# Ordering of the Pool engine's start-up and mid-kernel fills of the halo, pad and constant buffers

A Trainium2 kernel in raw Bass, reviewed for correctness before it was run.

## The reference

~~~python
import numpy as np
import jax
import jax.numpy as jnp
def _softmax(x, axis=-1):
    return jax.nn.softmax(x, axis=axis)
def _gelu(x):
    return jax.nn.gelu(x, approximate=True)
def _silu(x):
    return jax.nn.silu(x)
def _sigmoid(x):
    return jax.nn.sigmoid(x)
def _layernorm(x, axis=-1, eps=1e-05):
    m = jnp.mean(x, axis=axis, keepdims=True)
    v = jnp.var(x, axis=axis, keepdims=True)
    return (x - m) / jnp.sqrt(v + eps)
def _scatter_add(tgt, idx, src, axis=0):
    return tgt.at[idx].add(src)
def _segment_sum(src, seg, n):
    return jax.ops.segment_sum(src, seg, n)
kernel_name = 'mk_conv_preact_d4_conv_nchw8_r4_8d78a8'
def setup_inputs(seed: int=0):
    np.random.seed(seed)
    _w = jnp.asarray
    def _rec_inputs():
        import jax
        import jax.numpy as jnp
        _gk = jax.random.key(seed)
        x = -0.0001546 + 1 * jax.random.normal(jax.random.fold_in(_gk, 1), (4, 8, 256, 256), jnp.float32)
        return x
    x = _rec_inputs()
    def _L0_conv_setup():
        import jax, jax.numpy as jnp
        import numpy as np
        key = jax.random.key(seed)
        k1, k2, k3 = jax.random.split(key, 3)
        x = jax.random.normal(k1, (16, 8, 256, 256), dtype=jnp.float32)
        weight = jax.random.normal(k2, (8, 8, 3, 3), dtype=jnp.float32) * 0.1
        bias = jax.random.normal(k3, (8,), dtype=jnp.float32) * 0.1
        return {'x': x, 'weight': weight, 'bias': bias}
    _L0_conv_all = _L0_conv_setup()
    _L0_conv_in = {k: v for k, v in _L0_conv_all.items() if k in ('weight', 'bias')}
    del _L0_conv_all
    def _L1_conv_setup():
        import jax, jax.numpy as jnp
        import numpy as np
        key = jax.random.key(seed)
        k1, k2, k3 = jax.random.split(key, 3)
        x = jax.random.normal(k1, (16, 8, 256, 256), dtype=jnp.float32)
        weight = jax.random.normal(k2, (8, 8, 3, 3), dtype=jnp.float32) * 0.1
        bias = jax.random.normal(k3, (8,), dtype=jnp.float32) * 0.1
        return {'x': x, 'weight': weight, 'bias': bias}
    _L1_conv_all = _L1_conv_setup()
    _L1_conv_in = {k: v for k, v in _L1_conv_all.items() if k in ('weight', 'bias')}
    del _L1_conv_all
    def _L2_conv_setup():
        import jax, jax.numpy as jnp
        import numpy as np
        B, E, N, D, F = (2, 8, 256, 256, 1024)
        key = jax.random.key(seed)
        k_x, k_w1, k_w2 = jax.random.split(key, 3)
        x = jax.random.normal(k_x, (B, E, N, D), dtype=jnp.float32)
        w1 = jax.random.normal(k_w1, (E, D, F), dtype=jnp.float32) * (1.0 / np.sqrt(D))
        b1 = jnp.zeros((E, F), dtype=jnp.float32)
        w2 = jax.random.normal(k_w2, (E, F, D), dtype=jnp.float32) * (1.0 / np.sqrt(F))
        b2 = jnp.zeros((E, D), dtype=jnp.float32)
        return {'x': x, 'w1': w1, 'b1': b1, 'w2': w2, 'b2': b2}
    _L2_conv_all = _L2_conv_setup()
    _L2_conv_in = {k: v for k, v in _L2_conv_all.items() if k in ('w1', 'b1', 'w2', 'b2')}
    del _L2_conv_all
    def _L3_conv_setup():
        import jax, jax.numpy as jnp
        import numpy as np
        key = jax.random.key(seed)
        k1, k2, k3 = jax.random.split(key, 3)
        x = jax.random.normal(k1, (16, 8, 256, 256), dtype=jnp.float32)
        weight = jax.random.normal(k2, (8, 8, 3, 3), dtype=jnp.float32) * 0.1
        bias = jax.random.normal(k3, (8,), dtype=jnp.float32) * 0.1
        return {'x': x, 'weight': weight, 'bias': bias}
    _L3_conv_all = _L3_conv_setup()
    _L3_conv_in = {k: v for k, v in _L3_conv_all.items() if k in ('weight', 'bias')}
    del _L3_conv_all
    return {'x': x, 'L0_conv_weight': _L0_conv_in['weight'], 'L0_conv_bias': _L0_conv_in['bias'], 'L1_conv_weight': _L1_conv_in['weight'], 'L1_conv_bias': _L1_conv_in['bias'], 'L2_conv_w1': _L2_conv_in['w1'], 'L2_conv_b1': _L2_conv_in['b1'], 'L2_conv_w2': _L2_conv_in['w2'], 'L2_conv_b2': _L2_conv_in['b2'], 'L3_conv_weight': _L3_conv_in['weight'], 'L3_conv_bias': _L3_conv_in['bias']}
def reference(x, L0_conv_weight, L0_conv_bias, L1_conv_weight, L1_conv_bias, L2_conv_w1, L2_conv_b1, L2_conv_w2, L2_conv_b2, L3_conv_weight, L3_conv_bias):
    import jax
    import jax.numpy as jnp
    def _L0_conv_ref(x, weight, bias):
        import jax, jax.numpy as jnp
        import numpy as np
        out = jax.lax.conv_general_dilated(x, weight, window_strides=(1, 1), padding=((1, 1), (1, 1)), dimension_numbers=('NCHW', 'OIHW', 'NCHW'))
        return out + bias[None, :, None, None]
    def _L1_conv_ref(x, weight, bias):
        import jax, jax.numpy as jnp
        import numpy as np
        out = jax.lax.conv_general_dilated(x, weight, window_strides=(1, 1), padding=((1, 1), (1, 1)), dimension_numbers=('NCHW', 'OIHW', 'NCHW'))
        return out + bias[None, :, None, None]
    def _L2_conv_ref(x, w1, b1, w2, b2):
        import jax, jax.numpy as jnp
        import numpy as np
        B, E, N, D, F = (2, 8, 256, 256, 1024)
        h = jnp.einsum('bend,edf->benf', x, w1) + b1[None, :, None, :]
        h = jax.nn.gelu(h, approximate=False)
        out = jnp.einsum('benf,efd->bend', h, w2) + b2[None, :, None, :]
        return out
    def _L3_conv_ref(x, weight, bias):
        import jax, jax.numpy as jnp
        import numpy as np
        out = jax.lax.conv_general_dilated(x, weight, window_strides=(1, 1), padding=((1, 1), (1, 1)), dimension_numbers=('NCHW', 'OIHW', 'NCHW'))
        return out + bias[None, :, None, None]
    def _gn(v, G=4, eps=1e-05):
        B_, C_, H_, W_ = v.shape
        g = v.reshape(B_, G, C_ // G, H_, W_)
        m = jnp.mean(g, axis=(2, 3, 4), keepdims=True)
        s = jnp.var(g, axis=(2, 3, 4), keepdims=True)
        return ((g - m) / jnp.sqrt(s + eps)).reshape(v.shape)
    def _ln_c(v, eps=1e-06):
        m = jnp.mean(v, axis=1, keepdims=True)
        s = jnp.var(v, axis=1, keepdims=True)
        return (v - m) / jnp.sqrt(s + eps)
    def _ln_t(v, eps=1e-05):
        m = jnp.mean(v, axis=-1, keepdims=True)
        s = jnp.var(v, axis=-1, keepdims=True)
        return (v - m) / jnp.sqrt(s + eps)
    def _to_tokens(v):
        B_, C_, H_, W_ = v.shape
        return v.reshape(B_, C_, H_ * W_).transpose(0, 2, 1)
    def _from_tokens(t, like):
        B_, C_, H_, W_ = like.shape
        return t.transpose(0, 2, 1).reshape(B_, C_, H_, W_)
    x = x + _L0_conv_ref(_gn(x), L0_conv_weight, L0_conv_bias)
    x = x + _L1_conv_ref(_gn(x), L1_conv_weight, L1_conv_bias)
    x = x + _L2_conv_ref(_gn(x), L2_conv_w1, L2_conv_b1, L2_conv_w2, L2_conv_b2)
    x = x + _L3_conv_ref(_gn(x), L3_conv_weight, L3_conv_bias)
    return x
_drawn_inputs = setup_inputs
def setup_inputs(seed=0):
    import zlib
    import numpy as np
    out = dict(_drawn_inputs(seed))
    spreads = {'L2_conv_b1': (0.0, 0.284), 'L2_conv_b2': (0.0, 0.1)}
    factors = {}
    for name, (base, spread) in spreads.items():
        noise = np.random.default_rng([zlib.crc32(name.encode()), seed]).standard_normal(out[name].shape)
        drawn = base * np.exp(spread * noise) if base else spread * noise
        out[name] = jnp.asarray(drawn.astype(out[name].dtype))
    for name, factor in factors.items():
        out[name] = (out[name] * factor).astype(out[name].dtype)
    return out
~~~

## The kernel before

This version failed with a data race:

~~~text
RaceCondition: Serialization hazard (Pool instruction with Q7 core 2 writing SBUF partitions 32-47 then Pool instruction with Q7 core 0 writing SBUF partitions 32-47): the earlier instruction is Pool instruction #5 and engine Pool is only synchronized with Pool instructions through #4 when the current instruction issues; two Q7 cores both reading, or both writing, the same 16 SBUF partitions at the same time can corrupt data and hang the Pool engine (seen on trn2 hardware). Make the Pool engine wait for the earlier instruction's completion before it issues the current one.
Earlier instruction:
I-398 :  PL Memset out=[dt.float32@RS_72_set+2:[[8, 128], [1, 1]]] mode=Const constant=3204448256  update:S[half_ok]++1
Current instruction:
I-399 :  PL Memset out=[dt.uint32@HALO0_54_set+133120:[[4160, 17], [1, 2080]]] mode=Const constant=1409307648  update:S[ones_ok]++1
~~~

Parts that the change does not touch are left out, as marked.

~~~python
from contextlib import ExitStack
import concourse.bass as bass
from concourse import mybir
ALU = mybir.AluOpType
ACT = mybir.ActivationFunctionType
F32 = mybir.dt.float32
F16 = mybir.dt.float16
U32 = mybir.dt.uint32
ds = bass.ds
P = 128
NB, NC, NH, NW = 4, 8, 256, 256
R = 8
W2 = 2
HALF_P = NC * R
NT = NH // R
NJ = NW // W2
IMG = NT * NJ
CH = 512
NCH = IMG // CH
TC = CH // NJ
NPR = NCH // 2
PITCH = NJ + 2
GROUP = 2 * R * W2
EPS = 1e-5
NE, NF = 8, 1024
FT = NF // P
DH = W2
NPAIR = NB // 2
TT = 2 * NT
XS, WS, HS = 64.0, 256.0, 16.0
HK = 48
KH = HK + 1
SIDE, EDGE, CWN = P, P + HALF_P, P + 2 * HALF_P
RING = 5
G_RING = 4
G2_BANK, TR_BANK, STAT_BANK = 4, 6, 5
L3_BANKS = (1, 2, 3, 0, 4)
WARM_UP = 8
RSTD_STEPS = 3
HALO_HALF = 128
SPLIT = NCH // 2
PRODUCTS = ((0, 0), (1, 0), (0, 1))
# ... lines 43 to 46 left out
PIECES = [(g, i, n) for g in range(12) for i, n in pieces(g)]
PIECE_OF = {(g, i + k): m for m, (g, i, n) in enumerate(PIECES) for k in range(n)}
FIRST_PIECE = {g: PIECE_OF[g, 0] for g in range(12)}
ORDER = [("c", g, i) for g in range(8) for i in range(NCH)]
ORDER += [("y", b, i) for b in range(2) for i in range(NCH)]
for _g in range(8, 12):
    for _k in range(NPR):
        if _g < 10:
            ORDER += [("y", _g - 6, 2 * _k), ("y", _g - 6, 2 * _k + 1)]
        if (_g, _k) != (8, 0):
            _q = NCH * _g + 2 * _k - 2
            ORDER += [("c", _q // NCH, _q % NCH), ("c", _q // NCH, _q % NCH + 1)]
ORDER += [("c", 11, NCH - 2), ("c", 11, NCH - 1)]
X_NEW_AT = {k: n + 1 for n, k in enumerate(ORDER)}
PREPARED = {(g, k): (NCH * (g - 6) + 2 * k, NCH * (g - 6) + 2 * k + 1)
            for g in (6, 7) for k in range(NPR)}
def stat_of_step(g):
    return g if g < 8 else g + 4
def image_of_step(g):
    return g % 4
def bass_program(nc, x, consts, cw, w1, w2, out):
    ctx = ExitStack()
    def at(name, offset, shape, dt):
        return nc.alloc_sbuf_tensor_at(name, shape, dt, offset=offset)
    def sem(name):
        return nc.alloc_semaphore(name)
    base = (nc.sbuf_base + 31) // 32 * 32
    X_OFF = base
    XY_OFF = X_OFF + NB * IMG * 4
    XN_OFF = XY_OFF + NB * IMG * 4
    XN_SLOT = 2 * NT * PITCH * 2
    HALO_OFF = XN_OFF + 2 * XN_SLOT
    CW_OFF = HALO_OFF + 2 * XN_SLOT
    SCR_OFF = CW_OFF + 3 * 2 * CWN * 2
    C_OFF = SCR_OFF + 2 * 2 * CH * 4
    X = at("X", X_OFF, [P, NB * IMG], F32)
    XT = at("XT", XY_OFF, [P, NPAIR, TT, DH, NC, 2, R], F16)
    YT = at("YT", XY_OFF, [P, NPAIR, TT, DH, NC, R], F32)
    XN = [at(f"XN{s}", XN_OFF + s * XN_SLOT, [P, 2, NT, PITCH], F16) for s in range(2)]
    HALO = [at(f"HALO{s}", HALO_OFF + s * XN_SLOT, [P, 2, NT, PITCH], F16) for s in range(2)]
    HID = [at(f"HID{p}", XN_OFF + p * XN_SLOT, [P, 2, FT, CH], F16) for p in range(NPAIR)]
    W1F = at("W1F", HALO_OFF, [P, DH * NF], F32)
    W1S = at("W1S", HALO_OFF + DH * NF * 4, [P, 2, DH * NF], F16)
    W2F = at("W2F", HALO_OFF + XN_SLOT, [P, FT * NW], F32)
    W2S = at("W2S", HALO_OFF + XN_SLOT + FT * NW * 4, [P, 2, FT * NW], F16)
    PRE = at("PRE", XY_OFF + 3 * IMG * 4, [P, NCH, CH], F32)
    PRE3 = at("PRE3", XN_OFF + XN_SLOT, [P, NCH, CH], F32)
    CWF = at("CWF", XY_OFF, [P, 3, CWN], F32)
    CWT = at("CWT", CW_OFF, [P, 2, 3, CWN], F16)
    SCR = at("SCR", SCR_OFF, [P, 2, 2 * CH], F32)
    o = C_OFF
    CONST = at("CONST", o, [P, 2 * P + (FT + DH) * NE], F32); o += (2 * P + (FT + DH) * NE) * 4
    ST = at("ST", o, [P, 4, NCH, 6], F32); o += 4 * NCH * 6 * 4
    MV = at("MV", o, [P, 16, 2], F32); o += 16 * 2 * 4
    SM = at("SM", o, [P, 16, 5], F32); o += 16 * 5 * 4
    SC = at("SC", o, [P, 16, 2], F32); o += 16 * 2 * 4
    RS = at("RS", o, [P, 8], F32); o += 32
    assert o <= nc.sbuf_usable_end, (o, nc.sbuf_usable_end)
    IDF, GRP, BT = CONST[:, 0:P], CONST[:, P:2 * P], CONST[:, 2 * P:]
    HALF = RS[:, 2:3]
    PS = nc.alloc_psum_tensor("PS", [P, 8 * CH], F32)
    def bank(k, p0=0, p1=P):
        if isinstance(k, int):
            return PS[p0:p1, k * CH:(k + 1) * CH]
        return PS[p0:p1, ds(k * CH, CH)]
    def conv_bank(q):
        return q % RING if q < 8 * NCH else L3_BANKS[(q - 8 * NCH) % RING]
    def stat_psum(n, col):
        k = 0 if n == 12 else STAT_BANK
        return PS[:, k * CH + col:k * CH + col + 1]
    def pre(m):
        return PRE[:, m % NCH] if m < 3 * NCH else PRE3[:, m % NCH]
    def xt_part(m, part):
        b, j = m // NCH, m % NCH
        tt = (b % 2) * NT + j * TC
        return XT[:, b // 2, tt:tt + TC, :, :, part, :].rearrange("p t h c r -> p (t h c) r")
    def tr_bank(m):
        return bank(TR_BANK + m % 2).rearrange("p (k r) -> p k r", r=R)
    def yt_part(e, p, dh):
        if isinstance(e, int):
            return YT[:, p, :, dh, e, :]
        return YT[:, p, :, dh, ds(e, 1), :].rearrange("p t e r -> p t (e r)")
    def x_chunk(b, i, n=1):
        return X[:, b * IMG + i * CH:b * IMG + (i + n) * CH]
    x0_in = [sem(f"x0_in{k}") for k in range(4)]
    x1_in = [sem(f"x1_in{k}") for k in range(2)]
    x2_in, x3_in = sem("x2_in"), sem("x3_in")
    cst_in, cw_in = sem("cst_in"), sem("cw_in")
    ones_in = sem("ones_in")
    halo_a = [sem(f"halo_a{s}") for s in range(2)]
    halo_b = [sem(f"halo_b{s}") for s in range(2)]
    w1_in, w2_in = sem("w1_in"), sem("w2_in")
    out_done = sem("out_done")
    half_ok = sem("half_ok")
    pads_ok = [sem(f"pads_ok{s}") for s in range(2)]
    ones_ok = sem("ones_ok")
    zero_ok = [sem(f"zero_ok{s}") for s in range(2)]
    cw_hi, cw_ok = sem("cw_hi"), sem("cw_ok")
    bn_ok = sem("bn_ok")
    mv_ok = sem("mv_ok")
    mean_mm = sem("mean_mm")
    dev_ok = sem("dev_ok")
    spread_ok = sem("spread_ok")
    var_mm = sem("var_mm")
    var_ok = sem("var_ok")
    rstd_ok = sem("rstd_ok")
    norm_ok = sem("norm_ok")
    xn_ok = sem("xn_ok")
    hi_ok = sem("hi_ok")
    lo_ok = sem("lo_ok")
    side_mm = sem("side_mm")
    conv_mm = sem("conv_mm")
    x_new = sem("x_new")
    pre_ok = sem("pre_ok")
    pre_mm = sem("pre_mm")
    xt_hi = sem("xt_hi")
    xt_lo = sem("xt_lo")
    w1_hi, w1_ok = sem("w1_hi"), sem("w1_ok")
    w2_hi, w2_ok = sem("w2_hi"), sem("w2_ok")
    g1_mm = sem("g1_mm")
    gelu_ok = sem("gelu_ok")
    hid_hi, hid_ok = sem("hid_hi"), sem("hid_ok")
    g2_mm = sem("g2_mm")
    yt_ok = sem("yt_ok")
    ty_mm = sem("ty_mm")
    block = ctx.enter_context(nc.Block())
    @block.sync
    def _(sp):
        def load_image(b, t0, t1, signal):
            sp.dma_start(X[:, b * IMG + t0 * NJ:b * IMG + t1 * NJ], x[b][:, t0 * NJ:t1 * NJ]
                         ).then_inc(signal, 16)
        def store_image(b, t0, t1):
            sp.dma_start(out[b][:, t0 * NJ:t1 * NJ], X[:, b * IMG + t0 * NJ:b * IMG + t1 * NJ]
                         ).then_inc(out_done, 16)
        for k in range(4):
            load_image(0, k * NT // 4, (k + 1) * NT // 4, x0_in[k])
        for k in range(2):
            load_image(1, k * NT // 2, (k + 1) * NT // 2, x1_in[k])
        load_image(2, 0, NT, x2_in)
        def shifted_rows(s, rows, p0, p1, by, t0, nt, shift, signal):
            run = (nt - 1) * PITCH + NJ
            src = XN[s][p0:p1:R].rearrange("p k t j -> p k (t j)")
            dst = HALO[s][rows:rows + (p1 - p0 + R - 1) // R].rearrange("p k t j -> p k (t j)")
            f = (t0 + by) * PITCH + 1 + shift
            sp.dma_start(dst[:, :, t0 * PITCH:t0 * PITCH + run], src[:, :, f:f + run]
                         ).then_inc(signal, 16)
        def halo_part(s, t0, t1, signal):
            for below in range(2):
                row = 0 if below else R - 1
                u0, u1 = (t0, min(t1, NT - 1)) if below else (max(t0, 1), t1)
                by = 1 if below else -1
                for half in range(2):
                    to = half * HALF_P
                    shifted_rows(s, to + 16 * below, row, P, by, u0, u1 - u0, 0, signal)
                    w = 1 - half
                    shifted_rows(s, to + 32 + 8 * below, w * HALF_P + row, (w + 1) * HALF_P,
                                 by, u0, u1 - u0, -1 if w == 1 else 1, signal)
        def halos(g):
            s = g % 2
            if g >= 2:
                sp.wait_ge(conv_mm, NCH * (g - 1))
            sp.wait_ge(pads_ok[s], 1 if g < 8 else 2)
            sp.wait_ge(zero_ok[s], 2 if g < 8 else 4)
            sp.wait_ge(lo_ok, PIECE_OF[g, SPLIT] + 1)
            halo_part(s, 0, NT // 2, halo_a[s])
            sp.wait_ge(lo_ok, PIECE_OF[g, NCH - 1] + 1)
            halo_part(s, NT // 2, NT, halo_b[s])
        def copy_ones():
            for p0 in (HK, HALF_P + HK):
                sp.dma_start(HALO[1][p0:p0 + 1, 0], HALO[0][p0:p0 + 1, 0]).then_inc(ones_in, 16)
        def load_w1(e):
            if e > 0:
                sp.wait_ge(w1_ok, e)
            sp.dma_start(W1F[:], w1[e]).then_inc(w1_in, 16)
        def load_w2(e):
            if e > 0:
                sp.wait_ge(w2_ok, e)
            sp.dma_start(W2F[:], w2[e]).then_inc(w2_in, 16)
        for g in range(8):
            halos(g)
            if g == 0:
                load_image(3, 0, NT, x3_in)
                sp.wait_ge(ones_ok, 2)
                copy_ones()
        sp.wait_ge(conv_mm, NCH * 7)
        load_w1(0)
        sp.wait_ge(conv_mm, NCH * 8)
        load_w2(0)
        for e in range(1, NE):
            load_w1(e)
            load_w2(e)
        sp.wait_ge(ones_ok, 4)
        sp.wait_ge(g2_mm, 4 * NE)
        copy_ones()
        for g in range(8, 12):
            halos(g)
            if g >= 9:
                sp.wait_ge(x_new, X_NEW_AT["c", g - 1, NCH - 1])
                store_image(g - 9, 0, NT)
        for i in range(NCH):
            sp.wait_ge(x_new, X_NEW_AT["c", 11, i])
            store_image(NB - 1, TC * i, TC * (i + 1))
        sp.wait_ge(out_done, 16 * (NB - 1 + NCH))
    ONES_BITS = 0x54005400
    @block.gpsimd
    def _(pool):
        def set_ones():
            for p0 in (32, HALF_P + 32):
                rows = HALO[0][p0:p0 + KH - 32, 0].rearrange("p t j -> p (t j)")
                pool.memset(rows.bitcast(U32), ONES_BITS).then_inc(ones_ok, 1)
        def zero_halo(s):
            for p0 in (0, HALF_P):
                pool.memset(HALO[s][p0:p0 + HK, :, 0:NT:NT - 1], 0.0).then_inc(zero_ok[s], 1)
        def zero_pads(s):
            pool.memset(XN[s][:, :, :, 0:PITCH:PITCH - 1], 0.0).then_inc(pads_ok[s], 1)
        def scale_and_bias(n):
            pool.wait_ge(var_ok, 2 * (n + 1))
            r0, t = RS[:, 0:1], RS[:, 1:2]
            pool.tensor_tensor(r0, SM[:, n, 2:3], HALF, ALU.pow).then_inc(rstd_ok, 1)
            pool.wait_ge(rstd_ok, RSTD_STEPS * n + 1)
            pool.tensor_scalar(t, r0, r0, SM[:, n, 4:5], ALU.mult, ALU.mult).then_inc(rstd_ok, 1)
            pool.wait_ge(rstd_ok, RSTD_STEPS * n + 2)
            pool.tensor_scalar(SC[:, n, 0:1], t, 1.5 * XS, r0, ALU.add, ALU.mult
                               ).then_inc(rstd_ok, 1)
            pool.wait_ge(rstd_ok, RSTD_STEPS * n + 3)
            pool.tensor_tensor(SC[:, n, 1:2], SM[:, n, 3:4], SC[:, n, 0:1], ALU.mult
                               ).then_inc(norm_ok, 1)
        def low_part(m):
            g, i, n = PIECES[m]
            pool.wait_ge(xn_ok, m + 1)
            pool.wait_ge(hi_ok, m + 1)
            rows = slice(i * TC, (i + n) * TC)
            pool.tensor_tensor(XN[g % 2][:, 1, rows, 1:NJ + 1],
                               SCR[:, m % 2, 0:n * CH].rearrange("p (t j) -> p t j", j=NJ),
                               XN[g % 2][:, 0, rows, 1:NJ + 1], ALU.subtract).then_inc(lo_ok, 1)
        def low_parts(g):
            for k in range(len(pieces(g))):
                low_part(FIRST_PIECE[g] + k)
        def pre_chunk(m):
            b, j = m // NCH, m % NCH
            if m == 0:
                pool.wait_ge(cw_ok, 1)
            if NCH <= m < 3 * NCH:
                pool.wait_ge(pre_mm, m - NCH + 1)
            if m == 3 * NCH:
                pool.wait_ge(conv_mm, NCH * 8)
            pool.wait_ge(norm_ok, 8 + b + 1)
            pool.tensor_scalar(pre(m), x_chunk(b, j), SC[:, 8 + b, 0:1], SC[:, 8 + b, 1:2],
                               ALU.mult, ALU.add).then_inc(pre_ok, 1)
        pool.memset(HALF, -0.5).then_inc(half_ok, 1)
        set_ones()
        pool.wait_ge(ones_ok, 2)
        for s in range(2):
            zero_halo(s)
            zero_pads(s)
        pool.wait_ge(half_ok, 1)
        for n in range(4):
            scale_and_bias(n)
            low_parts(n)
        scale_and_bias(4)
        low_parts(4)
        scale_and_bias(5)
        scale_and_bias(6)
        low_parts(5)
        scale_and_bias(7)
        low_parts(6)
        scale_and_bias(8)
        for k in range(NPR):
            pre_chunk(2 * k)
            pre_chunk(2 * k + 1)
            low_part(FIRST_PIECE[7] + k)
        for b in range(1, NB):
            scale_and_bias(8 + b)
            for j in range(NCH):
                pre_chunk(NCH * b + j)
        pool.wait_ge(g1_mm, NE * NPAIR * FT)
        set_ones()
        pool.wait_ge(ones_ok, 4)
        zero_halo(0)
        pool.wait_ge(g2_mm, 4 * (NE - 1) + 2)
        zero_pads(0)
        scale_and_bias(12)
        low_part(FIRST_PIECE[8])
        low_part(FIRST_PIECE[8] + 1)
        pool.wait_ge(g2_mm, 4 * NE)
        zero_halo(1)
        zero_pads(1)
        for k in range(2, len(pieces(8))):
            low_part(FIRST_PIECE[8] + k)
        for g in range(9, 12):
            scale_and_bias(g + 4)
            low_parts(g)
    @block.scalar
    def _(act):
        act.dma_start(CWF[:].rearrange("p l k -> p (l k)"), cw).then_inc(cw_in, 16)
        act.dma_start(CONST[:], consts).then_inc(cst_in, 16)
        act.wait_ge(half_ok, 1)
        act.activation(RS[:, 3:4], HALF, ACT.Gelu)
        def normalise_piece(m):
            g, i, n = PIECES[m]
            s, b, k = g % 2, image_of_step(g), stat_of_step(g)
            src = x_chunk(b, i, n)
            act.activation(XN[s][:, 0, i * TC:(i + n) * TC, 1:NJ + 1],
                           src.rearrange("p (t j) -> p t j", j=NJ), ACT.Identity,
                           bias=SC[:, k, 1:2], scale=SC[:, k, 0:1]).then_inc(hi_ok, 1)
            if m >= 2:
                act.wait_ge(lo_ok, m - 1)
            act.activation(SCR[:, m % 2, 0:n * CH], src, ACT.Identity,
                           bias=SC[:, k, 1:2], scale=SC[:, k, 0:1]).then_inc(xn_ok, 1)
        def slot_free(g):
            act.wait_ge(norm_ok, stat_of_step(g) + 1)
            if g >= 2:
                act.wait_ge(side_mm, NPR * (g - 1))
                act.wait_ge(halo_a[g % 2], HALO_HALF * (g // 2))
                act.wait_ge(halo_b[g % 2], HALO_HALF * (g // 2))
            if g == 8:
                act.wait_ge(hid_ok, NE * NPAIR * FT)
            if g in (8, 9):
                act.wait_ge(g2_mm, 4 * (NE - 1) + 2 * (g - 7))
        def normalise(g):
            slot_free(g)
            for k in range(len(pieces(g))):
                normalise_piece(FIRST_PIECE[g] + k)
        def xt_high(m):
            act.wait_ge(pre_mm, m + 1)
            act.copy(xt_part(m, 0), tr_bank(m)).then_inc(xt_hi, 1)
        def split_high(src, dst, landed, made, e):
            act.wait_ge(landed, 16 * e + 16)
            act.activation(dst[:, 0], src[:], ACT.Copy, scale=WS).then_inc(made, 1)
        def gelu(e, ft, a):
            act.wait_ge(g1_mm, a + 1)
            act.activation(SCR[:, ft % 2, 0:CH], bank(ft % G_RING), ACT.Gelu,
                           bias=BT[:, ds(e * FT + ft, 1)], scale=1.0 / (XS * WS)
                           ).then_inc(gelu_ok, 1)
        def first_hidden():
            for ft in range(FT):
                if ft == 0:
                    act.wait_ge(lo_ok, FIRST_PIECE[8])
                elif ft >= 2:
                    act.wait_ge(hid_ok, ft - 1)
                gelu(0, ft, ft)
                xt_high(2 * NCH + ft)
                if ft == 3:
                    split_high(W2F, W2S, w2_in, w2_hi, 0)
        def last_hidden(e):
            for ft in range(FT):
                a = e * 16 + FT + ft
                act.wait_ge(hid_ok, a - 1)
                gelu(e, ft, a)
                act.wait_ge(gelu_ok, a + 1)
                act.activation(HID[1][:, 0, ft], SCR[:, ft % 2, 0:CH], ACT.Copy, scale=HS
                               ).then_inc(hid_hi, 1)
        def hidden(e, p):
            for ft in range(FT):
                act.wait_ge(hid_ok, e * 16 + p * FT + (ft - 1))
                gelu(e, ft, e * 16 + p * FT + ft)
        def next_w1(e):
            act.wait_ge(g1_mm, e * 16)
            split_high(W1F, W1S, w1_in, w1_hi, e)
        def result(e, p, dh):
            act.wait_ge(g2_mm, e * 4 + (p * DH + dh + 1))
            act.activation(
                yt_part(e, p, dh),
                bank(G2_BANK + dh).rearrange("p (t r) -> p t r", r=R),
                ACT.Identity, bias=BT[:, ds(e * DH + (NE * FT + dh), 1)],
                scale=1.0 / (HS * WS)).then_inc(yt_ok, 1)
        def results(e):
            for p in range(NPAIR):
                for dh in range(DH):
                    result(e, p, dh)
        act.wait_ge(cst_in, 16)
        for g in range(7):
            normalise(g)
        slot_free(7)
        for k in range(NPR):
            normalise_piece(FIRST_PIECE[7] + k)
            xt_high(2 * k)
            xt_high(2 * k + 1)
        for k in range(NPR):
            xt_high(NCH + 2 * k)
            xt_high(NCH + 2 * k + 1)
            if k == 2:
                split_high(W1F, W1S, w1_in, w1_hi, 0)
        first_hidden()
        for j in range(NCH):
            xt_high(3 * NCH + j)
            if j == NCH // 2:
                result(0, 0, 0)
        result(0, 0, 1)
        hidden(0, 1)
        next_w1(1)
        result(0, 1, 0)
        result(0, 1, 1)
        def expert(e):
            act.wait_ge(g2_mm, e * 4)
            split_high(W2F, W2S, w2_in, w2_hi, e)
            with act.Fori(0, NPAIR) as p:
                hidden(e, p)
        with act.Fori(1, NE - 1) as e:
            expert(e)
            next_w1(e + 1)
            results(e)
        e = NE - 1
        act.wait_ge(g2_mm, e * 4)
        split_high(W2F, W2S, w2_in, w2_hi, e)
        hidden(e, 0)
        result(e, 0, 0)
        result(e, 0, 1)
        last_hidden(e)
        slot_free(8)
        normalise_piece(FIRST_PIECE[8])
        result(e, 1, 0)
        normalise_piece(FIRST_PIECE[8] + 1)
        result(e, 1, 1)
        for k in range(2, len(pieces(8))):
            normalise_piece(FIRST_PIECE[8] + k)
        for g in range(9, 12):
            normalise(g)
    @block.vector
    def _(dve):
        bn_count = [0]
        def stats_chunk(n, src, slot):
            dve.bn_stats(ST[:, n % 4, slot], src).then_inc(bn_ok, 1)
            bn_count[0] += 1
        def aggregate(n):
            dve.wait_ge(bn_ok, bn_count[0])
            dve.bn_aggr(MV[:, n], ST[:, n % 4].rearrange("p c s -> p (c s)")
                        ).then_inc(mv_ok, 1)
        def deviation(n):
            dve.wait_ge(mean_mm, n + 1)
            mean = stat_psum(n, 0)
            dve.tensor_tensor(SM[:, n, 0:1], MV[:, n, 0:1], mean, ALU.subtract
                              ).then_inc(dev_ok, 1)
            dve.tensor_scalar(SM[:, n, 3:4], mean, -1.0, None, ALU.mult).then_inc(dev_ok, 1)
            dve.wait_ge(dev_ok, 2 * n + 2)
            dve.scalar_tensor_tensor(out=SM[:, n, 1:2], in0=SM[:, n, 0:1],
                                     scalar=SM[:, n, 0:1], in1=MV[:, n, 1:2],
                                     op0=ALU.mult, op1=ALU.add).then_inc(spread_ok, 1)
        def variance(n):
            dve.wait_ge(var_mm, n + 1)
            dve.tensor_scalar(SM[:, n, 2:3], stat_psum(n, 1), EPS, None, ALU.add
                              ).then_inc(var_ok, 1)
            dve.tensor_scalar(SM[:, n, 4:5], stat_psum(n, 1), EPS, -0.5 * XS, ALU.add, ALU.mult
                              ).then_inc(var_ok, 1)
        def input_stats(b, i):
            if b == 0:
                dve.wait_ge(x0_in[i // 2], 16)
            elif b == 1:
                dve.wait_ge(x1_in[i // 4], 16)
            else:
                dve.wait_ge(x2_in if b == 2 else x3_in, 16)
            stats_chunk(b, x_chunk(b, i), i)
        def conv_update(g, i):
            q, xc = NCH * g + i, x_chunk(image_of_step(g), i)
            dve.wait_ge(conv_mm, q + 1)
            dve.scalar_tensor_tensor(out=xc, in0=bank(conv_bank(q)), scalar=1.0 / (XS * WS),
                                     in1=xc, op0=ALU.mult, op1=ALU.add).then_inc(x_new, 1)
        def conv_stats(g, i):
            dve.wait_ge(x_new, X_NEW_AT["c", g, i])
            stats_chunk(4 + g, x_chunk(image_of_step(g), i), i)
        def xt_low(m):
            dve.wait_ge(xt_hi, m + 1)
            dve.tensor_tensor(xt_part(m, 1), tr_bank(m), xt_part(m, 0), ALU.subtract
                              ).then_inc(xt_lo, 1)
        def mlp_chunk(b, i):
            m = NCH * b + i
            xc = x_chunk(b, i)
            dve.wait_ge(ty_mm, m + 1)
            dve.tensor_tensor(xc, bank(TR_BANK + m % 2), xc, ALU.add).then_inc(x_new, 1)
            dve.wait_ge(x_new, X_NEW_AT["y", b, i])
            stats_chunk(12 + b, xc, i)
        def split_low(src, dst, landed, high, made, e):
            dve.wait_ge(landed, 16 * e + 16)
            dve.wait_ge(high, e + 1)
            dve.scalar_tensor_tensor(out=dst[:, 1], in0=src[:], scalar=WS, in1=dst[:, 0],
                                     op0=ALU.mult, op1=ALU.subtract).then_inc(made, 1)
        dve.wait_ge(cw_in, 16)
        dve.tensor_scalar(CWT[:, 0], CWF[:], WS, None, ALU.mult).then_inc(cw_hi, 1)
        dve.wait_ge(cw_hi, 1)
        dve.scalar_tensor_tensor(out=CWT[:, 1].rearrange("p l k -> p (l k)"),
                                 in0=CWF[:].rearrange("p l k -> p (l k)"), scalar=WS,
                                 in1=CWT[:, 0].rearrange("p l k -> p (l k)"),
                                 op0=ALU.mult, op1=ALU.subtract).then_inc(cw_ok, 1)
        for i in range(NCH):
            input_stats(0, i)
        aggregate(0)
        deviation(0)
# ... lines 534 to 656 left out
    def _(pe):
# ... lines 658 to 671 left out
        def centre(g, i):
# ... lines 673 to 681 left out
            to, rows = bank(conv_bank(q)), slice(i * TC, (i + 1) * TC)
            for n, (part, w) in enumerate(((0, 0), (0, 1), (1, 0))):
                if n == 0:
                    pe.wait_ge(hi_ok, PIECE_OF[g, i] + 1)
# ... lines 686 to 689 left out
        def sides(g, i, part, w, last):
            s, l, k = g % 2, g // 4, conv_bank(NCH * g + i)
            rows = slice(i * TC, (i + 1) * TC)
            pe.matmul(bank(k, HALF_P, P), CWT[0:HALF_P, w, l, SIDE:EDGE],
                      XN[s][0:HALF_P, part, rows, 2:NJ + 2], start=False, stop=False)
            mm = pe.matmul(bank(k, 0, HALF_P), CWT[HALF_P:P, w, l, SIDE:EDGE],
                           XN[s][HALF_P:P, part, rows, 0:NJ], start=False, stop=False)
            if last:
                mm.then_inc(side_mm, 1)
        def halo(g, i, part, w, last):
            s, l, k = g % 2, g // 4, conv_bank(NCH * g + i)
            rows, kh = slice(i * TC, (i + 1) * TC), KH if part == 0 else HK
            pe.matmul(bank(k, 0, HALF_P), CWT[0:kh, w, l, EDGE:CWN],
                      HALO[s][0:kh, part, rows, 0:NJ], start=False, stop=last)
            mm = pe.matmul(bank(k, HALF_P, P), CWT[HALF_P:HALF_P + kh, w, l, EDGE:CWN],
                           HALO[s][HALF_P:HALF_P + kh, part, rows, 0:NJ],
                           start=False, stop=last)
            if last:
                mm.then_inc(conv_mm, 1)
        def tiles(pair, behind):
            for c in range(2):
                if behind is not None and c == 0:
                    g, k = behind
                    arrived = halo_a if 2 * k < SPLIT else halo_b
                    pe.wait_ge(arrived[g % 2], HALO_HALF * (g // 2 + 1))
                for n, (part, w) in enumerate(PRODUCTS):
                    if pair is not None:
                        g, k = pair
# ... lines 718 to 721 left out
        def before_step(g):
            if g == 0:
                pe.wait_ge(cw_ok, 1)
            pe.wait_ge(pads_ok[g % 2], 1 if g < 8 else 2)
            pe.wait_ge(zero_ok[g % 2], 2 if g < 8 else 4)
            if g == 0:
                pe.wait_ge(ones_ok, 2)
            if g == 8:
                pe.wait_ge(ones_ok, 4)
            if g in (1, 9):
                pe.wait_ge(ones_in, 32 if g == 1 else 64)
# ... lines 733 to 906 left out
CONVS = ("L0", "L1", "L3")
def conv_bands(np, weights, biases):
    bands = np.zeros((3, P, CWN), np.float32)
    for l in range(3):
# ... lines 911 to 913 left out
        for ro in range(R):
            for ri in range(max(0, ro - 1), min(R, ro + 2)):
# ... lines 916 to 919 left out
                side[1, :, ri, :, ro] = taps[:, ri - ro + 1, 0]
        edge = np.zeros((W2, HALF_P, NC, R), np.float32)
        for wo in range(W2):
            for below in range(2):
# ... lines 924 to 930 left out
        bands[l, :, 0:P] = centre.reshape(P, P)
        bands[l, :, SIDE:EDGE] = side.reshape(P, HALF_P)
        bands[l, :, EDGE:CWN] = edge.reshape(P, HALF_P)
    return bands.transpose(1, 0, 2).reshape(P, 3 * CWN)
def kernel(**inputs):
# ... lines 936 to 942 left out
    arrays["x"] = tiled.transpose(0, 5, 1, 3, 2, 4).reshape(NB, P, IMG)
    same = np.arange(P) % HALF_P // (2 * R)
    group = np.where(same[:, None] == same[None, :], np.float32(1.0 / GROUP), np.float32(0.0))
    b1 = given["L2_conv_b1"].reshape(NE * FT, P).transpose(1, 0)
# ... lines 947 to 954 left out
    t = {name: nc.dram_tensor(name, a.shape, F32, kind="ExternalInput").ap()
         for name, a in arrays.items()}
    out = nc.dram_tensor("out", (NB, P, IMG), F32, kind="ExternalOutput").ap()
# ... lines 958 to 962 left out
~~~

## The change

The Pool engine writes a −0.5 constant, the bias "ones" rows, the zero halo rows and the zero pads. It does so at the start and, for all but the −0.5 constant, again after the expert layer has used the same SBUF. Some fills start at partition 32, 64 or 96, so different Q7 cores can serve the same partitions in successive instructions. The helpers now take the round number, and each fill is followed by a wait on its own semaphore, so no fill is in flight when the next Pool instruction issues.

~~~diff
--- before.py
+++ after.py
@@ -249,17 +249,20 @@
         sp.wait_ge(out_done, 16 * (NB - 1 + NCH))
     ONES_BITS = 0x54005400
     @block.gpsimd
     def _(pool):
-        def set_ones():
-            for p0 in (32, HALF_P + 32):
+        def set_ones(nth):
+            for k, p0 in enumerate((32, HALF_P + 32)):
                 rows = HALO[0][p0:p0 + KH - 32, 0].rearrange("p t j -> p (t j)")
                 pool.memset(rows.bitcast(U32), ONES_BITS).then_inc(ones_ok, 1)
-        def zero_halo(s):
-            for p0 in (0, HALF_P):
+                pool.wait_ge(ones_ok, 2 * nth + k + 1)
+        def zero_halo(s, nth):
+            for k, p0 in enumerate((0, HALF_P)):
                 pool.memset(HALO[s][p0:p0 + HK, :, 0:NT:NT - 1], 0.0).then_inc(zero_ok[s], 1)
-        def zero_pads(s):
+                pool.wait_ge(zero_ok[s], 2 * nth + k + 1)
+        def zero_pads(s, nth):
             pool.memset(XN[s][:, :, :, 0:PITCH:PITCH - 1], 0.0).then_inc(pads_ok[s], 1)
+            pool.wait_ge(pads_ok[s], nth + 1)
         def scale_and_bias(n):
             pool.wait_ge(var_ok, 2 * (n + 1))
             r0, t = RS[:, 0:1], RS[:, 1:2]
             pool.tensor_tensor(r0, SM[:, n, 2:3], HALF, ALU.pow).then_inc(rstd_ok, 1)
@@ -293,14 +296,13 @@
             pool.wait_ge(norm_ok, 8 + b + 1)
             pool.tensor_scalar(pre(m), x_chunk(b, j), SC[:, 8 + b, 0:1], SC[:, 8 + b, 1:2],
                                ALU.mult, ALU.add).then_inc(pre_ok, 1)
         pool.memset(HALF, -0.5).then_inc(half_ok, 1)
-        set_ones()
-        pool.wait_ge(ones_ok, 2)
+        pool.wait_ge(half_ok, 1)
+        set_ones(0)
         for s in range(2):
-            zero_halo(s)
-            zero_pads(s)
-        pool.wait_ge(half_ok, 1)
+            zero_halo(s, 0)
+            zero_pads(s, 0)
         for n in range(4):
             scale_and_bias(n)
             low_parts(n)
         scale_and_bias(4)
@@ -319,19 +321,18 @@
             scale_and_bias(8 + b)
             for j in range(NCH):
                 pre_chunk(NCH * b + j)
         pool.wait_ge(g1_mm, NE * NPAIR * FT)
-        set_ones()
-        pool.wait_ge(ones_ok, 4)
-        zero_halo(0)
+        set_ones(1)
+        zero_halo(0, 1)
         pool.wait_ge(g2_mm, 4 * (NE - 1) + 2)
-        zero_pads(0)
+        zero_pads(0, 1)
         scale_and_bias(12)
         low_part(FIRST_PIECE[8])
         low_part(FIRST_PIECE[8] + 1)
         pool.wait_ge(g2_mm, 4 * NE)
-        zero_halo(1)
-        zero_pads(1)
+        zero_halo(1, 1)
+        zero_pads(1, 1)
         for k in range(2, len(pieces(8))):
             low_part(FIRST_PIECE[8] + k)
         for g in range(9, 12):
             scale_and_bias(g + 4)
~~~

## The check

The check is the build for the chip, then a run in the instruction-level simulator with its race detector on. The run must end, and the outputs must be finite and agree with the reference within bounds. The ways it can end:

A. it passes
B. a data race: two accesses to the same memory (SBUF, PSUM or DRAM) that nothing orders, a PSUM bank conflict among them
C. a semaphore race: a wait that different increments can meet, or an increment or clear that is not ordered with a wait and can change what the wait sees
D. deadlock or hang: instructions wait on each other for ever, whether the build finds the cycle, the simulator stops, or the run times out
E. NaN or inf turns up in an output or on the way
F. wrong values: finite, but they differ from the reference by more than the check allows
G. a read of memory that was never written or still holds another tile's data, or an access out of bounds
H. the build refuses the kernel: no space, an operand or instruction that the hardware rules do not allow, or a check of the builder such as low-precision accumulation
I. the chip stops the program with an error

## The review, before the run

**Core mapping.** The earlier report has core 0 writing partitions 32-47 for a memset that starts at partition 32, so cores count from the start partition. The risky Pool instructions are therefore those not starting at 0: `set_ones` at 32 and 96, and the second half of `zero_halo` at 64. All other visible Pool work starts at partition 0 and keeps one mapping. The Trainium skill ("GPSIMD Engine Reference") says consecutive Pool instructions are no barrier between cores, while an instruction completes only when all eight cores are done. A wait on instruction k therefore covers everything up to k.

**First round.**
- HALF is followed by `pool.wait_ge(half_ok, 1)`, which closes the reported pair.
- `set_ones(0)` waits for 1, then 2.
- `zero_halo(s, 0)` waits for 1, then 2 on `zero_ok[s]`.
- `zero_pads(s, 0)` waits for 1 on `pads_ok[s]`.
- Nothing is in flight when `scale_and_bias(0)` starts.

**Second round.**
- `set_ones(1)` waits for 3 and 4, `zero_halo(s, 1)` for 3 and 4, and `zero_pads(s, 1)` for 2.
- Each semaphore has only Pool increments, so each value is met by one fill. Every wait follows its own increment, so there is no new cycle.
- Consumers still expect 2/4 on `zero_ok`, 1/2 on `pads_ok` and 2/4 on `ones_ok`, and the totals are unchanged.

**Entry into `set_ones(1)`.** The preceding Pool instruction is `pre_chunk(31)`, with core 2 on partitions 32-47. No direct wait on `pre_ok` stands here, only `pool.wait_ge(g1_mm, NE * NPAIR * FT)`, which is 128. Image 3's `pre_chunk` outputs are transposed on PE, become XT, and feed the pair-1 GEMMs. The last `g1_mm` therefore follows `pre_ok` reaching 32, provided PE waits on it. That PE code is not shown. This place deserves the least trust among the Pool pairs.

**Entry into `zero_halo(1, 1)`.** `low_part(FIRST_PIECE[8] + 1)` may still be running. The first memset starts at 0 with 48 partitions, so cores 0-2 keep their partitions. The memset at 64 comes after the wait for 3, which also covers `low_part`. Safe.

**Aliases.**
- HALO[0] covers W1F and W1S (16384 of 16640 bytes). The second fill comes after all 128 GEMM-1 groups.
- HALO[1] covers W2 and is filled after `g2_mm` reaches 32.
- XN[0] is HID[0]; its pads are rewritten after `g2_mm` reaches 30, when the last expert's pair 0 is done.
- XN[1] is HID[1] and PRE3; its pads are rewritten after 32.
- PRE overlaps XT of image 3 only, and image 3 uses PRE3.
- YT of expert e lies exactly on XT of channel e (32 bytes each).

**Halo contents.** `set_ones` writes rows 32-48 in part 0. Rows 32-47 are then covered by the zero rows and the DMAs. Row 48 keeps 0x5400, which is fp16 64.0 = XS, for the bias. Part 1 reads only HK rows, so the unwritten row 48 there is never read. `copy_ones` reads a fully written row after `ones_ok` reaches 2 or 4. Each half-halo issues 8 DMAs × 16 = 128 = `HALO_HALF`.

**Pool data hazards.** The RS steps are chained by `rstd_ok`, SC by `norm_ok`, and PRE slots by `pre_mm`. HALF is waited for before `pow`.

**Numerics and build.** No operand, shape or value changes, only waits. The earlier version built and ran to its second kernel fill.

**Remaining risk.** The earlier run stopped almost at once, so it says nothing about later work. Most of DVE and PE is unseen, including the PSUM sharing among conv, statistics and GEMM-2 banks. The visible bank choices look deliberate: `stat_psum` sends n = 12 to bank 0, and `L3_BANKS` starts at 1. In `sides` and `halo`, the two row tiles write different halves of a bank.

A 0.75, B 0.11, C 0.02, D 0.03, E 0.01, F 0.05, G 0.01, H 0.01, I 0.01
Forecast: A.

## The result

The version failed with a data race.

~~~text
PsumBankConflict: PSUM bank conflict (core 0): PE WRITE(PS) and the earlier PE WRITE(PS) both use PSUM bank 0, partitions 0-31, and nothing orders them: the earlier instruction is PE instruction #22 and engine PE is only synchronized with PE instructions through #2. PSUM collision: two Tensor Engine matmuls from different row tiles (stationary operands at SBUF partitions 64 and 0, tiling mode 64x64) write the same PSUM bank quadrant (partitions 0-63 and 0-63) without ordering. The PE array runs different row tiles of one tiling mode concurrently; on trn2 this is NRT error 1004 (PSUM_COLLISION) at 4 or more fp32 columns per matmul and silently wrong sums at 1-2 columns. Order the two with a semaphore wait, or put them on different banks. (neuron-cc's scheduler fences such pairs, in a pass concourse does not run; Tile serializes the accesses to each PSUM bank.)
Prior Instruction I-2406 :  PE Matmult out=[dt.float32@PS_set:[[4096, 64], [1, 512]]] in=[dt.float16@XN0_52_set+532480:[[8320, 64], [130, 4], [1, 128]], dt.float16@CWT_65_set+99200:[[1536, 64], [1, 64]]] start_tensor_calc=False stop_tensor_calc=False tile_size=(64, 64) tile_position=(64, 0) 
Current Instruction I-2429 :  PE Matmult out=[dt.float32@PS_set:[[4096, 64], [1, 512]]] in=[dt.float16@HALO0_54_set:[[8320, 49], [130, 4], [1, 128]], dt.float16@CWT_65_set+192:[[1536, 49], [1, 64]]] start_tensor_calc=False stop_tensor_calc=False tile_size=(64, 64) tile_position=(0, 0) 
~~~

## The repair

A later version passed the same check. Against the failing version:

~~~diff
--- before.py
+++ after.py
@@ -351,19 +351,19 @@
                            src.rearrange("p (t j) -> p t j", j=NJ), ACT.Identity,
                            bias=SC[:, k, 1:2], scale=SC[:, k, 0:1]).then_inc(hi_ok, 1)
             if m >= 2:
                 act.wait_ge(lo_ok, m - 1)
             act.activation(SCR[:, m % 2, 0:n * CH], src, ACT.Identity,
                            bias=SC[:, k, 1:2], scale=SC[:, k, 0:1]).then_inc(xn_ok, 1)
         def slot_free(g):
             act.wait_ge(norm_ok, stat_of_step(g) + 1)
             if g >= 2:
-                act.wait_ge(side_mm, NPR * (g - 1))
+                act.wait_ge(side_mm, 2 * NPR * (g - 1))
                 act.wait_ge(halo_a[g % 2], HALO_HALF * (g // 2))
                 act.wait_ge(halo_b[g % 2], HALO_HALF * (g // 2))
             if g == 8:
                 act.wait_ge(hid_ok, NE * NPAIR * FT)
             if g in (8, 9):
                 act.wait_ge(g2_mm, 4 * (NE - 1) + 2 * (g - 7))
         def normalise(g):
             slot_free(g)
             for k in range(len(pieces(g))):
@@ -685,40 +685,42 @@
                 if n == 0:
                     pe.wait_ge(hi_ok, PIECE_OF[g, i] + 1)
                 if n == 2:
                     pe.wait_ge(lo_ok, PIECE_OF[g, i] + 1)
                 pe.matmul(to, CWT[:, w, l, 0:P], XN[s][:, part, rows, 1:NJ + 1],
                           start=(n == 0), stop=False)
         def sides(g, i, part, w, last):
             s, l, k = g % 2, g // 4, conv_bank(NCH * g + i)
             rows = slice(i * TC, (i + 1) * TC)
-            pe.matmul(bank(k, HALF_P, P), CWT[0:HALF_P, w, l, SIDE:EDGE],
-                      XN[s][0:HALF_P, part, rows, 2:NJ + 2], start=False, stop=False)
-            mm = pe.matmul(bank(k, 0, HALF_P), CWT[HALF_P:P, w, l, SIDE:EDGE],
-                           XN[s][HALF_P:P, part, rows, 0:NJ], start=False, stop=False)
+            even = pe.matmul(bank(k, HALF_P, P), CWT[0:HALF_P, w, l, SIDE:EDGE],
+                             XN[s][0:HALF_P, part, rows, 2:NJ + 2], start=False, stop=False)
+            odd = pe.matmul(bank(k, 0, HALF_P), CWT[HALF_P:P, w, l, SIDE:EDGE],
+                            XN[s][HALF_P:P, part, rows, 0:NJ], start=False, stop=False)
             if last:
-                mm.then_inc(side_mm, 1)
+                even.then_inc(side_mm, 1)
+                odd.then_inc(side_mm, 1)
         def halo(g, i, part, w, last):
             s, l, k = g % 2, g // 4, conv_bank(NCH * g + i)
             rows, kh = slice(i * TC, (i + 1) * TC), KH if part == 0 else HK
             pe.matmul(bank(k, 0, HALF_P), CWT[0:kh, w, l, EDGE:CWN],
                       HALO[s][0:kh, part, rows, 0:NJ], start=False, stop=last)
             mm = pe.matmul(bank(k, HALF_P, P), CWT[HALF_P:HALF_P + kh, w, l, EDGE:CWN],
                            HALO[s][HALF_P:HALF_P + kh, part, rows, 0:NJ],
                            start=False, stop=last)
             if last:
                 mm.then_inc(conv_mm, 1)
         def tiles(pair, behind):
             for c in range(2):
                 if behind is not None and c == 0:
                     g, k = behind
                     arrived = halo_a if 2 * k < SPLIT else halo_b
                     pe.wait_ge(arrived[g % 2], HALO_HALF * (g // 2 + 1))
+                    pe.wait_ge(side_mm, 2 * (NPR * g + k + 1))
                 for n, (part, w) in enumerate(PRODUCTS):
                     if pair is not None:
                         g, k = pair
                         sides(g, 2 * k + c, part, w, n == 2 and c == 1)
                     if behind is not None:
                         g, k = behind
                         halo(g, 2 * k + c, part, w, n == 2)
         def before_step(g):
             if g == 0:
~~~

## Which parts matter

Each of these was run through the same check:

- only the part of the repair at lines 360 to 360 (from `act.wait_ge(side_mm, NPR * (g - 1))`) of the failing version: failed with a data race, as before
- only the part of the repair at lines 694 to 699 (from `pe.matmul(bank(k, HALF_P, P), CWT[0:HALF_P, w, l, SIDE:EDGE],`) of the failing version: failed with a data race, as before
- only the part of the repair at lines 716 to 716 (from `for n, (part, w) in enumerate(PRODUCTS):`) of the failing version: deadlocked ("DeadlockException: Deadlock detected! / simulate(): machine quiescent with 64 timeline(s) still parked — deadlock: /   core 0 I-110: parked on SemWait { wait: SyncWait { sync_type: semaphore, id: 137, ant_name: Some("lo_ok"), wait_mode: sem_ge_imm, wait_value: Some(8), wait_reg: None }, receive_overhead_ns: 0 }")
- the repair without its part at lines 360 to 360 (from `act.wait_ge(side_mm, NPR * (g - 1))`) of the failing version: failed with a data race ("RaceCondition: Single-core race (core 0) / WRITE(XN0_52) without proper synchronization with prior op READ(XN0_52) which is PE instruction #338, but this WRITE is only synchronized with PE instructions through #336. / Prior Instruction I-2818 :  PE Matmult out=[dt.float32@PS_set+1024:[[4096, 128], [1, 512]]] in=[dt.float16@XN0_52_set+3121:[[8320, 128], [130, 4], [1, 128]], dt.float16@CWT_65_set+768:[[1536, 128], [1, 128]]] start_tensor_calc=False stop_tensor_calc=False tile_size=(128, 128) tile_position=(0, 0) ")
- the repair without its part at lines 694 to 699 (from `pe.matmul(bank(k, HALF_P, P), CWT[0:HALF_P, w, l, SIDE:EDGE],`) of the failing version: deadlocked ("DeadlockException: Deadlock detected! / simulate(): machine quiescent with 64 timeline(s) still parked — deadlock: /   core 0 I-110: parked on SemWait { wait: SyncWait { sync_type: semaphore, id: 137, ant_name: Some("lo_ok"), wait_mode: sem_ge_imm, wait_value: Some(8), wait_reg: None }, receive_overhead_ns: 0 }")
- the repair without its part at lines 716 to 716 (from `for n, (part, w) in enumerate(PRODUCTS):`) of the failing version: failed with a data race, as before

## Why

The fault is not in the Pool fills. It is in PE code that the change did not touch: `sides`, `halo` and the wait in `tiles`.

**Which matmuls collide.** An XN row holds 2·32·130 = 8320 elements and a CWT row holds 2·3·256 = 1536.
- Prior, I-2406: 532480 = 64·8320, so it reads XN0 from partition 64, part 0, row 0, column 0. Its weights sit at 99200 = 64·1536 + 768 + 128, which is w = 1, l = 0, column `SIDE`. This is the second matmul of `sides` for g = 0, chunk 0, in the product (0, 1), the last of `PRODUCTS`. It writes bank 0, partitions 0-63, from row tile 64.
- Current, I-2429: it reads HALO0 from partition 0 over 49 rows, with weights at 192 = `EDGE`, w = 0. This is the first matmul of `halo` for chunk 0 in the first product. It writes the same bank and partitions from row tile 0.

**The pattern.** `sides` sends row tile 0 to the upper half of the bank and row tile 64 to the lower half. `halo` sends row tile 0 to the lower half and row tile 64 to the upper. Each helper alone keeps one row tile per half. Between the helpers, both halves change row tile.

**Nothing orders the two.** Before a halo group, the only wait in `tiles` is `pe.wait_ge(arrived[g % 2], HALO_HALF * (g // 2 + 1))`. For g = 0, `halo_a` traces back through the SP DMAs, `lo_ok`, `hi_ok`/`xn_ok` and `norm_ok`. None of these follows a side matmul. "Only synchronized with PE instructions through #2" would fit the first mean and variance matmuls reached through `norm_ok`, but their PE code is left out.

**The repair.** The curing line is `pe.wait_ge(side_mm, 2 * (NPR * g + k + 1))`: PE waits for the side matmuls of the pair whose halo it is about to add. Without that part the same race returns.

The other two parts support it.
- `even.then_inc(side_mm, 1)` and `odd.then_inc(side_mm, 1)` give two increments per pair. Without them only one arrives. The first halo group wants 2, the next 4, and later increments stand behind the waiting PE in its own stream. Both runs lacking this part but having the wait deadlocked. The printed `lo_ok` waiter is one of 64 parked timelines. That it is downstream of the parked PE is an inference.
- `act.wait_ge(side_mm, 2 * NPR * (g - 1))` rescales an old consumer. At the old threshold of 4·(g − 1) it would pass after half the increments. The run without it raced: a write of XN0 against a centre matmul still reading it. On its own this line changes nothing about the bank conflict.

So all three parts are needed together, and they cure the conflict by real ordering.

**Not settled.** Whether both increments are needed was not tested. A smaller form keeps the single increment and the old threshold, and waits for `NPR * g + k + 1`; not run. Its possible weak point is the even matmul, which runs in row tile 0 and carries no signal there, while the second halo matmul writes the same upper half from row tile 64. The passing version still signals `conv_mm` from the second halo matmul only, and it passed the check; what that count orders when a bank is reused is in PE code left out.

## On a chip

Harm on a chip is not shown for these two matmuls. The Trainium skill's PSUM page reports that two matmuls from different row tiles of one tiling mode in the same bank and quadrant raise error 1004 at four or more fp32 columns, and these write 512. That rests on the page and the tool message; whether the two really overlap in time here, with a DMA wait between them, is not shown.

## The review in hindsight

The step that went wrong is "In `sides` and `halo`, the two row tiles write different halves of a bank." That is true inside each helper and was taken as true across both. Setting the two side by side would have shown the conflict: `bank(k, 0, HALF_P)` takes `CWT[HALF_P:P, ...]` in `sides` and `CWT[0:kh, ...]` in `halo`, both with `start=False` on the same chunk's bank. The next question was what orders them. The printed `tiles` has a single wait, on DMA arrivals, and `side_mm` was consumed only by ACT in the code shown.

The review did not ask what orders one PE matmul against another, although the PSUM page says that different row tiles need software ordering.

It did say rightly that the earlier run stopped too soon to vouch for later work, and that PSUM sharing was a risk. It then gave B only 0.11 and placed the least trust among the Pool pairs in the entry to `set_ones(1)`. Its account of the Pool waits is not contradicted: this run reported no Pool hazard before it stopped.

## What to carry to other kernels

When a matmul uses part of the PE array, write down row tile, column tile and bank for every matmul that accumulates into that bank, across all helpers and phases. If two row tiles of one tiling mode reach the same bank and quadrant, look for a wait or an explicit drain that orders PE behind its own earlier matmuls; a wait on incoming data does that only where the data's own chain follows those matmuls, which was not so here for g = 0. When a semaphore's increments per step change, rescale every wait on it: here a missed producer deadlocked and a missed consumer raced. A repair of the first reported hazard says nothing about code the earlier run never reached.
